# Reordered start-up of the first block: scalar and vector prologues, weight-split schedule, and buffers for the quantised tiles

A Trainium2 kernel in raw Bass, reviewed for correctness before it was run.

## The reference

~~~python
import numpy as np
import jax
import jax.numpy as jnp
def _softmax(x, axis=-1):
    return jax.nn.softmax(x, axis=axis)
def _gelu(x):
    return jax.nn.gelu(x, approximate=True)
def _silu(x):
    return jax.nn.silu(x)
def _sigmoid(x):
    return jax.nn.sigmoid(x)
def _layernorm(x, axis=-1, eps=1e-05):
    m = jnp.mean(x, axis=axis, keepdims=True)
    v = jnp.var(x, axis=axis, keepdims=True)
    return (x - m) / jnp.sqrt(v + eps)
def _scatter_add(tgt, idx, src, axis=0):
    return tgt.at[idx].add(src)
def _segment_sum(src, seg, n):
    return jax.ops.segment_sum(src, seg, n)
kernel_name = 'mk_prb_d1_jaxref_r8_49486a'
def setup_inputs(seed: int=0):
    np.random.seed(seed)
    _w = jnp.asarray
    def _L0_attn_setup():
        import jax, jax.numpy as jnp
        import numpy as np
        B, T, H, S, F, G = (2, 256, 512, 128, 1248, 6)
        GRAD_ORDER_MIN = 4
        THD = 2.5
        key = jax.random.key(seed)
        ks = jax.random.split(key, 9)
        sc = 0.02
        hidden_states = jax.random.normal(ks[0], (B, T, H), jnp.float32)
        up_w = jax.random.normal(ks[1], (S, H), jnp.float32) * sc
        gate_w = jax.random.normal(ks[2], (S, H), jnp.float32) / np.sqrt(H)
        local_point = jax.random.normal(ks[3], (S,), jnp.float32)
        local_approx_output = jax.random.normal(ks[4], (H, S), jnp.float32) * sc
        fuse_weight = jax.random.normal(ks[5], (H, S, G), jnp.float32) * sc
        discount_factor = jnp.asarray(np.cumsum(np.log(np.arange(1, G + 1, dtype=np.float64))), jnp.float32)
        ffn_gate_w = jax.random.normal(ks[6], (F, H), jnp.float32) * sc
        ffn_up_w = jax.random.normal(ks[7], (F, H), jnp.float32) * sc
        ffn_down_w = jax.random.normal(ks[8], (H, F), jnp.float32) * sc
        return {'hidden_states': hidden_states, 'up_w': up_w, 'gate_w': gate_w, 'local_point': local_point, 'local_approx_output': local_approx_output, 'fuse_weight': fuse_weight, 'discount_factor': discount_factor, 'ffn_gate_w': ffn_gate_w, 'ffn_up_w': ffn_up_w, 'ffn_down_w': ffn_down_w}
    _L0_attn_in = _L0_attn_setup()
    def _L0_ffn_setup():
        import jax, jax.numpy as jnp
        import numpy as np
        import math
        SQRT7 = math.sqrt(7.0)
        EPS = 1e-05
        def int4_quant(x):
            beta = jnp.mean(jnp.abs(x), axis=-1, keepdims=True)
            x_q = jnp.clip(jnp.round(x * SQRT7 / (beta + EPS)), -8, 7)
            return x_q * (beta * SQRT7) / SQRT7
        def int8_quant(x):
            gamma = jnp.max(jnp.abs(x), axis=-1, keepdims=True)
            x_q = jnp.clip(jnp.round(x * 127.0 / (gamma + EPS)), -128, 127)
            return x_q * gamma / 127.0
        def bitlinear(x, w, scale):
            w_mean = jnp.mean(jnp.abs(w))
            w_q = jnp.clip(jnp.round(w / (w_mean + EPS)), -1.0, 1.0)
            w_eff = w_q * w_mean * scale
            return jnp.einsum('...i,oi->...o', x, w_eff)
        key = jax.random.key(seed)
        ks = jax.random.split(key, 4)
        H, I = (512, 1376)
        B, S = (2, 256)
        x = jax.random.normal(ks[0], (B, S, H), dtype=jnp.float32)
        w_gate = jax.random.uniform(ks[1], (I, H), jnp.float32, -1.0, 1.0) / np.sqrt(H)
        w_up = jax.random.uniform(ks[2], (I, H), jnp.float32, -1.0, 1.0) / np.sqrt(H)
        w_down = jax.random.uniform(ks[3], (H, I), jnp.float32, -1.0, 1.0) / np.sqrt(I)
        ones = jnp.ones((1,), jnp.float32)
        return {'x': x, 'w_gate': w_gate, 'w_up': w_up, 'w_down': w_down, 's_gate': ones, 's_up': ones, 's_down': ones}
    _L0_ffn_in = _L0_ffn_setup()
    _d = {'L0_attn_hidden_states': _L0_attn_in['hidden_states'], 'L0_attn_up_w': _L0_attn_in['up_w'], 'L0_attn_gate_w': _L0_attn_in['gate_w'], 'L0_attn_local_point': _L0_attn_in['local_point'], 'L0_attn_local_approx_output': _L0_attn_in['local_approx_output'], 'L0_attn_fuse_weight': _L0_attn_in['fuse_weight'], 'L0_attn_discount_factor': _L0_attn_in['discount_factor'], 'L0_attn_ffn_gate_w': _L0_attn_in['ffn_gate_w'], 'L0_attn_ffn_up_w': _L0_attn_in['ffn_up_w'], 'L0_attn_ffn_down_w': _L0_attn_in['ffn_down_w'], 'L0_ffn_w_gate': _L0_ffn_in['w_gate'], 'L0_ffn_w_up': _L0_ffn_in['w_up'], 'L0_ffn_w_down': _L0_ffn_in['w_down'], 'L0_ffn_s_gate': _L0_ffn_in['s_gate'], 'L0_ffn_s_up': _L0_ffn_in['s_up'], 'L0_ffn_s_down': _L0_ffn_in['s_down']}
    _x0 = _d['L0_attn_hidden_states']
    _d['L0_attn_hidden_states'] = jax.random.normal(jax.random.fold_in(jax.random.key(seed), 1), (2, 1024, 512), dtype=_x0.dtype)
    del _x0
    return _d
def reference(L0_attn_hidden_states, L0_attn_up_w, L0_attn_gate_w, L0_attn_local_point, L0_attn_local_approx_output, L0_attn_fuse_weight, L0_attn_discount_factor, L0_attn_ffn_gate_w, L0_attn_ffn_up_w, L0_attn_ffn_down_w, L0_ffn_w_gate, L0_ffn_w_up, L0_ffn_w_down, L0_ffn_s_gate, L0_ffn_s_up, L0_ffn_s_down):
    def _L0_attn_ref(hidden_states, up_w, gate_w, local_point, local_approx_output, fuse_weight, discount_factor, ffn_gate_w, ffn_up_w, ffn_down_w):
        import jax, jax.numpy as jnp
        import numpy as np
        B, T, H, S, F, G = (2, 256, 512, 128, 1248, 6)
        GRAD_ORDER_MIN = 4
        THD = 2.5
        approx_up = hidden_states @ up_w.T
        gate_pre = hidden_states @ gate_w.T
        delta = gate_pre - local_point
        neg_factor = jnp.where(delta > 0, 1.0, -1.0).astype(hidden_states.dtype)
        delta_abs = jnp.abs(delta)
        log_delta = jnp.log(delta_abs)
        keep = (delta_abs <= THD).astype(hidden_states.dtype)
        approx_out = approx_up @ local_approx_output.T
        for idx in range(G):
            m = idx + 1
            dterm = jnp.exp(log_delta * m - discount_factor[idx])
            if m % 2 == 1:
                dterm = dterm * neg_factor
            tmp = dterm * approx_up
            if m > GRAD_ORDER_MIN:
                tmp = tmp * keep
            approx_out = approx_out + tmp @ fuse_weight[:, :, idx].T
        ffn_out = jax.nn.silu(hidden_states @ ffn_gate_w.T) * (hidden_states @ ffn_up_w.T) @ ffn_down_w.T
        return approx_out + ffn_out
    def _L0_ffn_ref(x, w_gate, w_up, w_down, s_gate, s_up, s_down):
        import jax, jax.numpy as jnp
        import numpy as np
        import math
        SQRT7 = math.sqrt(7.0)
        EPS = 1e-05
        def int4_quant(x):
            beta = jnp.mean(jnp.abs(x), axis=-1, keepdims=True)
            x_q = jnp.clip(jnp.round(x * SQRT7 / (beta + EPS)), -8, 7)
            return x_q * (beta * SQRT7) / SQRT7
        def int8_quant(x):
            gamma = jnp.max(jnp.abs(x), axis=-1, keepdims=True)
            x_q = jnp.clip(jnp.round(x * 127.0 / (gamma + EPS)), -128, 127)
            return x_q * gamma / 127.0
        def bitlinear(x, w, scale):
            w_mean = jnp.mean(jnp.abs(w))
            w_q = jnp.clip(jnp.round(w / (w_mean + EPS)), -1.0, 1.0)
            w_eff = w_q * w_mean * scale
            return jnp.einsum('...i,oi->...o', x, w_eff)
        xq = int4_quant(x)
        gate = bitlinear(xq, w_gate, s_gate)
        up = bitlinear(xq, w_up, s_up)
        gate = jnp.square(jax.nn.relu(gate))
        inter = int8_quant(up * gate)
        return bitlinear(inter, w_down, s_down)
    x = L0_attn_hidden_states
    xn = _layernorm(x, axis=-1)
    x = x + _L0_attn_ref(xn, L0_attn_up_w, L0_attn_gate_w, L0_attn_local_point, L0_attn_local_approx_output, L0_attn_fuse_weight, L0_attn_discount_factor, L0_attn_ffn_gate_w, L0_attn_ffn_up_w, L0_attn_ffn_down_w) + _L0_ffn_ref(xn, L0_ffn_w_gate, L0_ffn_w_up, L0_ffn_w_down, L0_ffn_s_gate, L0_ffn_s_up, L0_ffn_s_down)
    return x
_drawn_inputs = setup_inputs
def setup_inputs(seed=0):
    import zlib
    import numpy as np
    out = dict(_drawn_inputs(seed))
    spreads = {}
    factors = {'L0_attn_local_approx_output': 2.74,
     'L0_attn_ffn_gate_w': 4.188,
     'L0_attn_ffn_up_w': 4.097,
     'L0_attn_ffn_down_w': 4.097}
    for name, (base, spread) in spreads.items():
        noise = np.random.default_rng([zlib.crc32(name.encode()), seed]).standard_normal(out[name].shape)
        drawn = base * np.exp(spread * noise) if base else spread * noise
        out[name] = jnp.asarray(drawn.astype(out[name].dtype))
    for name, factor in factors.items():
        out[name] = (out[name] * factor).astype(out[name].dtype)
    return out
~~~

## The kernel before

This version passed the check below.

Parts that the change does not touch are left out, as marked.

~~~python
import concourse.bass as bass
from concourse import mybir
from concourse.alu_op_type import AluOpType as ALU
from contextlib import ExitStack
ACT = mybir.ActivationFunctionType
F32 = mybir.dt.float32
F16 = mybir.dt.float16
BF16 = mybir.dt.bfloat16
AX_X = mybir.AxisListType.X
RADD = bass.bass_isa.ReduceOp.add
P = 128
MAGIC = 12582912.0
LN_EPS = 1e-5
Q_EPS = 1e-5
SQRT7 = 7.0 ** 0.5
THD = 2.5
WS = 64.0
RING = 3
def spans(n, step):
    return [(o, min(step, n - o)) for o in range(0, n, step)]
def bass_kernel(nc, x, w_s, w_f, w_f_tail, w_poly, w_down, w_bg, w_bu, w_bd, local_point, scal, ident, out):
    TOK, H = x.shape
    S = local_point.shape[0]
    G = w_poly.shape[1] // H - 1
    F = w_down.shape[0]
    I = w_bg.shape[1]
    BLK = 512
    NB = TOK // BLK
    TT = BLK // P
    KC = H // P
    F_TILES = spans(F, P)
    NF = len(F_TILES)
    I_CHUNKS = spans(I, P)
    NI = len(I_CHUNKS)
    B_COLS = spans(I, 512)
    NC = len(B_COLS)
    NM = G + 1
    D_UNITS = NM + NF
    assert S == P and BLK <= 512 and H == 512 and G == 6
    PER_BLOCK = 1 + NF + TT * NC + TT
    assert PER_BLOCK % RING == 0
    FIRST_D = PER_BLOCK - TT
    STEADY = [("S", 0)]
    for n in range(max(NF, TT * NC)):
        STEADY += [("F", n)] * (n < NF) + [("B", n)] * (n < TT * NC)
    FIRST = [("S", 0)] + [("F", n) for n in range(NF)] + [("B", n) for n in range(TT * NC)]
    STATS = 3
    QUANT = 5
    BIT = 9
    BIT_SCALE = 7
    ctx = ExitStack()
    with ctx:
        def sb(name, shape, dt):
            return ctx.enter_context(nc.sbuf_tensor(name, shape, dt))
        def sem(name):
            return ctx.enter_context(nc.semaphore(name))
        PIECES = [KC, KC, 6]
        NPIECES = sum(PIECES)
        NS = 2
        WF = sb("w_sf_split", [P, NS + 2 * NF + 1, 1024], F16)
        WD = sb("w_d_split", [P, D_UNITS + 1, 1024], F16)
        WB = sb("w_bit", [P, 2, KC * I], BF16)
        WBD = sb("w_bit_down", [P, NI, H], BF16)
        REGION = sb("region", [P, KC * I + H], F32)
# ... lines 65 to 90 left out
        lp = sb("local_point", [P, 1], F32)
        st6 = sb("st6", [P, 6], F32)
        unused = sb("unused", [P, 1], F32)
        mv = sb("mean_var", [P, TT, 2], F32)
        ve = sb("var_eps", [P, TT], F32)
        rs = sb("rstd", [P, TT], F32)
        neghalf = sb("neg_half", [P, 1], F32)
        xabs = sb("x_abs_sum", [P, TT], F32)
        beta = sb("beta", [P, TT], F32)
        beta_e = sb("beta_eps", [P, TT], F32)
        rbeta = sb("r_beta", [P, TT], F32)
        b2 = sb("beta_sq", [P, 1], F32)
        cB = sb("prod_scale", [P, 1], F32)
# ... lines 104 to 119 left out
        bankA = [ctx.enter_context(nc.psum_tensor(f"pair_a{n}", [P, 512], F32)) for n in range(RING)]
        bankB = [ctx.enter_context(nc.psum_tensor(f"pair_b{n}", [P, 512], F32)) for n in range(RING)]
        tpX = ctx.enter_context(nc.psum_tensor("tp_x", [P, 512], F32))
        tpQ = ctx.enter_context(nc.psum_tensor("tp_q", [P, 1024], BF16))
        NQ1 = 8
        tpX_b = tpX[:, :].bitcast(BF16)
        FIRST_X = [tpX, bankA[1], bankB[1], bankA[2]]
        FIRST_XQ = [tpQ[:, 0:H], tpQ[:, H:2 * H], tpX_b[:, 0:H], tpX_b[:, H:2 * H]]
        got_x = [sem(f"got_x{s}") for s in range(2)]
        got_first = [sem(f"got_first{s}") for s in range(2)]
        got_res = [sem(f"got_res{s}") for s in range(2)]
        stored = [sem(f"stored{s}") for s in range(2)]
        got_small = sem("got_small")
        got_ident = sem("got_ident")
        got_ws = sem("got_ws")
        got_wf = [sem(f"got_wf{j}") for j in range(NF)]
        got_bit = [[sem(f"got_bit{m}_{k}") for k in range(PIECES[m])] for m in range(3)]
        got_wd = [sem(f"got_wd{n}") for n in range(3)]
        const_ready = sem("const_ready")
# ... lines 139 to 175 left out
        q8T_ready = sem("q8T_ready")
        out_v = sem("out_v")
        def x_buffer(b, t):
            if isinstance(b, int) and b == 0 and t >= 2:
                return h32[:, t - 2, :]
            return xin[:, t % 2, :]
        def w_unit(t, u, part, lo=0, n=512):
            return t[:, u, 512 * part + lo:512 * part + lo + n]
        def raw_unit(t, u, n=512):
            return t[:, u + 1, :].bitcast(F32)[:, 0:n]
        S_UNITS = [(WF, u, 512, P) for u in range(NS)]
        F_UNITS = [(WF, NS + u, KC * F_TILES[u // 2][1], P) for u in range(2 * NF)]
        UNITS = S_UNITS + F_UNITS
        U_F = NS
        D_UNIT_K = [P] * NM + [n for _, n in F_TILES]
        D_EARLY = 10
# ... lines 192 to 195 left out
        BITS = [
# ... lines 197 to 200 left out
        FREE = (D_EARLY + 1) * H
        assert KC * I <= FREE
        DOWN_CHUNKS = [(0, 3), (3, 5), (5, 7), (7, 9), (9, 10), (10, 11)]
# ... lines 204 to 214 left out
        BIT_BASE = [0, PIECES[0], PIECES[0] + PIECES[1]]
        BIT_MEANS = 4
        BIT_SCAL = [0, 1, 2]
        PREP = {}
        def plan(i, *what):
            PREP[i] = PREP.get(i, []) + list(what)
        GATE, UP, DOWN = 0, 1, 2
        for i, what in {
            1: [("sum", GATE, 0)],
            2: [("sum", GATE, 1)],
            3: [("sum", GATE, 2), ("sum", GATE, 3)],
            4: [("mean", GATE), ("round", GATE, 0), ("sum", UP, 0), ("clip", GATE, 0), ("sum", UP, 1),
                ("round", GATE, 1)],
            5: [("clip", GATE, 1), ("round", GATE, 2), ("clip", GATE, 2), ("sum", UP, 2), ("sum", UP, 3),
                ("round", GATE, 3), ("clip", GATE, 3)],
            6: [("mean", UP), ("round", UP, 0), ("sum", DOWN, 0), ("clip", UP, 0), ("sum", DOWN, 1),
                ("round", UP, 1)],
            7: [("clip", UP, 1), ("round", UP, 2), ("clip", UP, 2), ("sum", DOWN, 2), ("sum", DOWN, 3),
                ("round", UP, 3), ("clip", UP, 3)],
            8: [("sum", DOWN, 4), ("sum", DOWN, 5), ("d", 0), ("d", 1)],
            9: [("mean", DOWN), ("round", DOWN, 0), ("clip", DOWN, 0), ("d", 2), ("round", DOWN, 1), ("clip", DOWN, 1)],
            10: [("round", DOWN, 2), ("d", 3), ("clip", DOWN, 2), ("round", DOWN, 3), ("d", 4), ("clip", DOWN, 3),
                 ("round", DOWN, 4), ("d", 5), ("clip", DOWN, 4), ("round", DOWN, 5), ("clip", DOWN, 5)],
        }.items():
            if i < NF:
                plan(i, ("split", U_F + 2 * i), *what, ("split", U_F + 2 * i + 1))
            else:
                plan(i, *what)
        for u in range(6, D_UNITS):
            plan(11 + u - 6, ("d", u))
        POOL_ROUNDS = (GATE, UP, DOWN)
        POOL_D = list(range(1, D_UNITS, 2))
        def no_prep(i):
            pass
        def unit_wait(eng, n):
            if n < U_F:
                eng.wait_ge(got_ws, 16)
            else:
                eng.wait_ge(got_wf[(n - U_F) // 2], 16)
        def d_unit_wait(eng, u):
            if u < NM:
# ... lines 256 to 264 left out
        def _(sp):
            x_t = x.rearrange("(n p) h -> n p h", p=P)
            out_t = out.rearrange("(n p) h -> n p h", p=P)
            def load_x(n, s):
                sp.dma_start(xin[:, s, :], x_t[n, :, :]).then_inc(got_x[s], 16)
            def load_res(n, s):
                sp.dma_start(res[:, s, :], x_t[n, :, :]).then_inc(got_res[s], 16)
            def load_f(j):
                sp.dma_start(WF[:, NS + 2 * j + 1:NS + 2 * j + 3, :].rearrange("p u c -> p (u c)").bitcast(F32),
                             w_f[:, 1024 * j:1024 * (j + 1)]).then_inc(got_wf[j], 16)
            def load_bit(m, k):
                raw = BITS[m][k][0]
                if m == DOWN:
                    c0, c1 = DOWN_CHUNKS[k]
                    if c1 - c0 == 1:
                        sp.dma_start(raw, w_bd[P * c0:P * c0 + chunk_rows(c0), :]).then_inc(got_bit[m][k], 16)
                    else:
                        sp.dma_start(raw.rearrange("p (c h) -> p c h", h=H),
                                     w_bd[P * c0:P * c1, :].rearrange("(c p) h -> p c h", p=P)
                                     ).then_inc(got_bit[m][k], 16)
                else:
                    sp.dma_start(raw, (w_bu if m else w_bg)[P * k:P * (k + 1), :]).then_inc(got_bit[m][k], 16)
            load_x(0, 0)
            sp.dma_start(idf[:, :], ident).then_inc(got_ident, 16)
            load_x(1, 1)
            for s in range(2):
                sp.dma_start(h32[:, s, :], x_t[2 + s, :, :]).then_inc(got_first[s], 16)
            sp.dma_start(WF[:, 1:NS + 1, :].rearrange("p u c -> p (u c)").bitcast(F32), w_s).then_inc(got_ws, 16)
            sp.dma_start(sc[:, :], scal.partition_broadcast(P)).then_inc(got_small, 16)
            sp.dma_start(lp[:, :], local_point).then_inc(got_small, 16)
            load_f(0)
            load_bit(GATE, 0)
            load_f(1)
            load_bit(GATE, 1)
            load_f(2)
            load_bit(GATE, 2)
# ... lines 301 to 310 left out
            load_f(6)
            sp.wait_ge(xq_tp, TT)
            for k in range(3, PIECES[DOWN]):
                load_bit(DOWN, k)
# ... lines 315 to 317 left out
            sp.dma_start(WF[:, NS + 2 * NF - 1:NS + 2 * NF + 1, :].bitcast(F32)[:, :, 0:tail],
                         w_f_tail.rearrange("p (u c) -> p u c", u=2)).then_inc(got_wf[NF - 1], 16)
            clipped(sp, GATE, PIECES[GATE] - 1)
            sp.dma_start(WD[:, 1:NM + 1, :].rearrange("p u c -> p (u c)").bitcast(F32), w_poly).then_inc(got_wd[0], 16)
            early = (D_EARLY - NM) * P
            sp.dma_start(WD[:, NM + 1:D_EARLY + 1, :].bitcast(F32),
# ... lines 324 to 327 left out
            sp.dma_start(WD[:, D_EARLY + 1:D_UNITS, :].bitcast(F32),
                         w_down[early:(NF - 1) * P, :].rearrange("(c p) h -> p c h", p=P)).then_inc(got_wd[2], 16)
            sp.dma_start(WD[0:D_UNIT_K[-1], D_UNITS, :].bitcast(F32), w_down[(NF - 1) * P:F, :]).then_inc(got_wd[2], 16)
            load_res(0, 0)
            load_res(1, 1)
            def down(b, front):
                for t in range(TT):
                    n = b * TT + t
                    if front and t < 2:
                        sp.wait_ge(xq_tp, TT * (b + 1) + t + 1)
                        load_x(TT * (b + 1) + t + 2, t)
                    sp.wait_ge(pair_free, PER_BLOCK * b + FIRST_D + t + 1)
                    sp.dma_start(out_t[n, :, :], res[:, t % 2, :]).then_inc(stored[t % 2], 16)
                    if front or t < TT - 2:
                        sp.wait_ge(stored[t % 2], 16 * (TT // 2) * b + 16 * (t // 2 + 1))
                        load_res(n + 2, t % 2)
            def next_x(b):
                for t in range(2):
                    sp.wait_ge(xq_tp, TT * b + t + 3)
                    load_x(TT * (b + 1) + t, t)
            with sp.Fori(0, NB - 2) as b:
# ... lines 349 to 352 left out
            for s in range(2):
                sp.wait_ge(stored[s], TOK // P // 2 * 16)
        @block.gpsimd
        def _(pool):
            pool.wait_ge(const_ready, 1)
            def rstd(n, t):
                pool.wait_ge(stats_v, STATS * n + STATS)
                nc.gpsimd.tensor_tensor(rs[:, t:t + 1], ve[:, t:t + 1], neghalf[:, :], ALU.pow).then_inc(rstd_ready, 1)
            def term_lo(b, m):
                pool.wait_ge(t_hi_ready, NM * b + m + 1)
                nc.gpsimd.tensor_tensor(t_lo[:, m, :], t32[:, m % 2, :], t_hi[:, m, :],
                                        ALU.subtract).then_inc(t_lo_ready, 1)
            def f_lo(b, j):
                rows = F_TILES[j][1]
                pool.wait_ge(h_hi_ready, NF * b + j + 1)
                nc.gpsimd.tensor_tensor(h_lo[0:rows, j, :], h32[0:rows, j % 2, :], h_hi[0:rows, j, :],
                                        ALU.subtract).then_inc(h_lo_ready, 1)
# ... lines 370 to 383 left out
                raw, _, rows = BITS[m][k]
                pool.wait_ge(bit_mean, BIT_MEANS * (m + 1))
                nc.gpsimd.tensor_scalar(raw, raw, rw[0:rows, m:m + 1], MAGIC, ALU.mult,
                                        ALU.add).then_inc(bit_round[m], 1)
            def up(b, order, prep):
                for i, (kind, n) in enumerate(order):
                    prep(i)
                    if kind == "S":
                        for m in range(NM):
                            term_lo(b, m)
                    elif kind == "F":
                        f_lo(b, n)
            def prep(i):
                for what, *n in PREP.get(i, []):
                    if what == "sum" and n[1] == PIECES[n[0]] - 1:
                        bit_total(n[0])
                    elif what == "round" and n[0] in POOL_ROUNDS:
                        bit_rounding(*n)
                    elif what == "d" and n[0] in POOL_D:
                        d_scale(*n)
# ... lines 404 to 413 left out
        def _(act):
            def front_abs(b, t):
                n = b * TT + t
                act.wait_ge(xn_ready, n + 1)
                if isinstance(b, int) and b == 0:
                    unused = t_hi[:, t, :]
                else:
                    act.wait_ge(xq_tp, n - 1)
                    unused = xq[:, t % 2, :]
                nc.scalar.activation(unused, x_buffer(b, t), ACT.Abs,
                                     accum_out=xabs[:, t:t + 1]).then_inc(xabs_ready, 1)
            def front_hi(b, t):
                n = b * TT + t
                act.wait_ge(x_tp, n + 1)
                bank = FIRST_X[t] if isinstance(b, int) and b == 0 else tpX
                nc.scalar.copy(xT_hi[:, :, P * t:P * (t + 1)],
                               bank[:, :].rearrange("p (k t) -> p k t", k=KC)).then_inc(xhi_ready, 1)
            def front_q(b, t):
                if isinstance(b, int) and b == 0:
                    bank = FIRST_XQ[t]
                    act.wait_ge(xq_tp, t // 2 * 2 + 2)
                else:
                    bank = tpQ[:, 0:KC * P]
                    act.wait_ge(xq_tp, b * TT + t + 1)
                nc.scalar.copy(xqT[:, :, P * t:P * (t + 1)],
                               bank.rearrange("p (k t) -> p k t", k=KC)).then_inc(xqT_ready, 1)
            def split_hi(n):
                tensor, u, cols, rows = UNITS[n]
                unit_wait(act, n)
                if n:
                    act.wait_ge(w_lo, n)
                nc.scalar.mul(w_unit(tensor, u, 0, 0, cols)[0:rows, :], raw_unit(tensor, u, cols)[0:rows, :],
                              WS).then_inc(w_hi, 1)
            def d_hi(u):
                d_unit_wait(act, u)
                if u:
                    act.wait_ge(wd_lo, u)
                rows = D_UNIT_K[u]
                if u in POOL_D:
                    act.wait_ge(wd_scaled, POOL_D.index(u) + 1)
                    nc.scalar.copy(w_unit(WD, u, 0)[0:rows, :], raw_unit(WD, u)[0:rows, :]).then_inc(wd_hi, 1)
                else:
                    nc.scalar.mul(w_unit(WD, u, 0)[0:rows, :], raw_unit(WD, u)[0:rows, :], WS).then_inc(wd_hi, 1)
            def bit_sum(m, k):
                raw, dst, rows = BITS[m][k]
                n = BIT_BASE[m] + k
                act.wait_ge(got_bit[m][k], 16)
                if n == NPIECES - 1:
                    act.wait_ge(tail_zero, 1)
                nc.scalar.activation(dst, raw, ACT.Abs, accum_out=wabs[0:rows, n:n + 1]).then_inc(bit_abs, 1)
            def bit_rounding(m, k):
                raw, _, rows = BITS[m][k]
                act.wait_ge(bit_mean, BIT_MEANS * (m + 1))
                nc.scalar.activation(raw, raw, ACT.Copy, bias=MAGIC,
                                     scale=rw[0:rows, m:m + 1]).then_inc(bit_round[m], 1)
            def terms(b):
                for m in range(NM):
                    act.wait_ge(term_ready, NM * b + m + 1)
                    nc.scalar.copy(t_hi[:, m, :], t32[:, m % 2, :]).then_inc(t_hi_ready, 1)
            def f_gate(b, j, i):
                rows = F_TILES[j][1]
                act.wait_ge(pair_ready, PER_BLOCK * b + i + 1)
                nc.scalar.activation(half[0:rows, i % RING, 0:BLK], bankA[i % RING][0:rows, 0:BLK], ACT.Silu,
                                     scale=1.0 / WS).then_inc(half_ready, 1)
            def f_hi(b, j, i):
                rows = F_TILES[j][1]
                act.wait_ge(pair_free, PER_BLOCK * b + i + 1)
                nc.scalar.copy(h_hi[0:rows, j, :], h32[0:rows, j % 2, :]).then_inc(h_hi_ready, 1)
            def b_gate(b, n, i):
                c = n % NC
                cols = B_COLS[c][1]
                act.wait_ge(pair_ready, PER_BLOCK * b + i + 1)
                nc.scalar.activation(half[:, i % RING, 0:cols], bankA[i % RING][:, 0:cols], ACT.Relu,
                                     scale=wsc[:, 0:1]).then_inc(relu_ready, 1)
                act.wait_ge(relu_ready, TT * NC * b + n + 1)
                nc.scalar.activation(half[:, i % RING, 0:cols], half[:, i % RING, 0:cols],
                                     ACT.Square).then_inc(half_ready, 1)
            def b_round(b, t):
                act.wait_ge(bit_v, BIT * (b * TT + t) + BIT_SCALE)
                nc.scalar.activation(prod, prod, ACT.Copy, bias=MAGIC, scale=qs[:, 0:1]).then_inc(q8_round, 1)
            def up(b, order, prep):
                due = None
                for i, (kind, n) in enumerate(order):
                    prep(i)
                    if kind == "S":
                        terms(b)
                    elif kind == "F":
                        f_gate(b, n, i)
                        if due is not None:
                            b_round(b, due)
                            due = None
                        f_hi(b, n, i)
# ... lines 506 to 513 left out
            def down(b, front):
                for t in range(TT):
                    n = b * TT + t
                    act.wait_ge(q8_tp, n + 1)
                    nc.scalar.copy(q8T[:, 0:NQ1, :], tpX_b.rearrange("p (c t) -> p c t", t=P))
                    nc.scalar.copy(q8T[:, NQ1:NI - 1, :],
# ... lines 520 to 522 left out
                    if front:
                        front_abs(b + 1, t)
                        front_hi(b + 1, t)
                        front_q(b + 1, t)
            act.wait_ge(got_ident, 16)
            nc.scalar.copy(idb[:, :], idf[:, :]).then_inc(idb_ready, 1)
            front_hi(0, 0)
            split_hi(0)
            front_hi(0, 1)
            split_hi(1)
            for t in range(2, TT):
                front_hi(0, t)
            for t in range(TT):
                front_abs(0, t)
                if t < 2:
                    split_hi(U_F + t)
            act.wait_ge(expo_ready, 2)
            nc.scalar.activation(ratio[:, :], expo[:, :], ACT.Exp).then_inc(ratio_ready, 1)
            def prep(i):
                for what, *n in PREP.get(i, []):
                    if what == "split":
                        split_hi(*n)
                    elif what == "d":
                        d_hi(*n)
                    elif what == "sum":
                        bit_sum(*n)
                    elif what == "round" and n[0] not in POOL_ROUNDS:
                        bit_rounding(*n)
                if i == 2:
                    for t in range(TT):
                        front_q(0, t)
            up(0, FIRST, prep)
            with act.Fori(0, NB - 1) as b:
                down(b, True)
                up(b + 1, STEADY, no_prep)
            down(NB - 1, False)
        @block.vector
        def _(dve):
            def front_stats(b, t):
                n = b * TT + t
                one = slice(t, t + 1)
                def step(k, ins):
                    ins.then_inc(stats_v, 1)
                    dve.wait_ge(stats_v, STATS * n + k)
                if not (isinstance(b, int) and b == 0):
# ... lines 568 to 575 left out
                nc.vector.tensor_scalar_add(ve[:, one], mv[:, t, 1:2], LN_EPS).then_inc(stats_v, 1)
            def front_xn(b, t):
                xt = x_buffer(b, t)
                dve.wait_ge(rstd_ready, b * TT + t + 1)
                nc.vector.tensor_scalar(xt, xt, mv[:, t, 0:1], rs[:, t:t + 1], ALU.subtract,
                                        ALU.mult).then_inc(xn_ready, 1)
            def front_quant(b, t):
                n = b * TT + t
                one = slice(t, t + 1)
                tmp = t32[:, t % 2, :]
                def step(k, ins):
                    ins.then_inc(quant_v, 1)
                    dve.wait_ge(quant_v, QUANT * n + k)
                dve.wait_ge(xabs_ready, n + 1)
                nc.vector.tensor_scalar_mul(beta[:, one], xabs[:, one], 1.0 / H)
                step(1, nc.vector.tensor_scalar(beta_e[:, one], xabs[:, one], 1.0 / H, Q_EPS, ALU.mult, ALU.add))
                step(2, nc.vector.reciprocal(rbeta[:, one], beta_e[:, one]))
                step(3, nc.vector.tensor_scalar(tmp, x_buffer(b, t), rbeta[:, one], SQRT7, ALU.mult, ALU.mult))
                step(4, nc.vector.tensor_scalar(tmp, tmp, MAGIC, MAGIC - 8.0, ALU.add, ALU.max))
                if isinstance(b, int) and b == 0 and t >= 2:
                    dve.wait_ge(xq_tp, t - 1)
                nc.vector.tensor_scalar(xq[:, t % 2, :], tmp, MAGIC + 7.0, MAGIC, ALU.min,
                                        ALU.subtract).then_inc(quant_v, 1)
            def front_lo(b, t):
                dve.wait_ge(xhi_ready, b * TT + t + 1)
                part = xT_hi[:, :, P * t:P * (t + 1)]
                bank = FIRST_X[t] if isinstance(b, int) and b == 0 else tpX
                nc.vector.tensor_tensor(xT_lo[:, :, P * t:P * (t + 1)],
                                        bank[:, :].rearrange("p (k t) -> p k t", k=KC), part,
                                        ALU.subtract).then_inc(xlo_ready, 1)
            def split_lo(n):
                tensor, u, cols, rows = UNITS[n]
                dve.wait_ge(w_hi, n + 1)
                nc.vector.scalar_tensor_tensor(w_unit(tensor, u, 1, 0, cols)[0:rows, :],
                                               raw_unit(tensor, u, cols)[0:rows, :], WS,
                                               w_unit(tensor, u, 0, 0, cols)[0:rows, :],
                                               ALU.mult, ALU.subtract).then_inc(w_lo, 1)
            def d_lo(u):
                rows = D_UNIT_K[u]
# ... lines 615 to 618 left out
            def bit_means(m):
                one = slice(m, m + 1)
                count = I * H
                def step(k, ins):
                    ins.then_inc(bit_mean, 1)
                    dve.wait_ge(bit_mean, BIT_MEANS * m + k)
                dve.wait_ge(bit_tot, m + 1)
# ... lines 626 to 632 left out
            def bit_clipping(m, k):
                raw, dst, _ = BITS[m][k]
                dve.wait_ge(bit_round[m], k + 1)
                nc.vector.tensor_scalar(dst, raw, MAGIC, 1.0, ALU.subtract, ALU.min).then_inc(bit_clip, 1)
                dve.wait_ge(bit_clip, 2 * (BIT_BASE[m] + k) + 1)
                nc.vector.tensor_scalar_max(dst, dst, -1.0).then_inc(bit_clip, 1)
            def terms(b, i):
                a, g = bankA[i % RING], bankB[i % RING]
                free = PER_BLOCK * b + i + 1
                dve.wait_ge(pair_ready, free)
                nc.vector.tensor_scalar_mul(t32[:, 0, :], a[:, :], 1.0 / WS).then_inc(term_ready, 1)
                nc.vector.tensor_scalar(delta[:, :], g[:, :], 1.0 / WS, lp[:, 0:1], ALU.mult,
                                        ALU.subtract).then_inc(pair_free, 1)
                dve.wait_ge(pair_free, free)
                for m in range(1, NM):
                    if m == 5:
                        dve.wait_ge(term_ready, NM * b + m)
                        nc.vector.scalar_tensor_tensor(delta[:, :], delta[:, :], THD, delta[:, :], ALU.is_le,
                                                       ALU.mult).then_inc(keep_v, 1)
                        dve.wait_ge(keep_v, 2 * b + 1)
                        nc.vector.scalar_tensor_tensor(delta[:, :], delta[:, :], -THD, delta[:, :], ALU.is_ge,
                                                       ALU.mult).then_inc(keep_v, 1)
# ... lines 655 to 661 left out
            def f_product(b, j, i):
                rows = F_TILES[j][1]
                dve.wait_ge(half_ready, half_count(b, i))
                if j >= 2:
                    dve.wait_ge(h_lo_ready, NF * b + j - 1)
                nc.vector.scalar_tensor_tensor(h32[0:rows, j % 2, :], bankB[i % RING][0:rows, :], 1.0 / WS,
                                               half[0:rows, i % RING, :], ALU.mult, ALU.mult).then_inc(pair_free, 1)
# ... lines 669 to 678 left out
            def b_scale(b, t):
                def step(k, ins):
                    ins.then_inc(bit_v, 1)
                    dve.wait_ge(bit_v, BIT * (b * TT + t) + k)
                bt = beta[:, t:t + 1]
# ... lines 684 to 692 left out
            def b_store(b, t):
                base = BIT * (b * TT + t)
                dve.wait_ge(q8_round, b * TT + t + 1)
                nc.vector.tensor_scalar(q8[:, t, :], prod, MAGIC, 127.0, ALU.subtract, ALU.min).then_inc(bit_v, 1)
                dve.wait_ge(bit_v, base + 8)
                nc.vector.tensor_scalar_max(q8[:, t, :], q8[:, t, :], -128.0).then_inc(bit_v, 1)
            def up(b, order, prep):
                for i, (kind, n) in enumerate(order):
                    prep(i)
                    if kind == "S":
                        terms(b, i)
                    elif kind == "F":
                        f_product(b, n, i)
                    else:
                        if n % NC == 0 and n > 0:
                            b_store(b, n // NC - 1)
                            dve.wait_ge(bit_v, BIT * (b * TT + n // NC) - 1)
                        b_product(b, n, i)
                b_store(b, TT - 1)
            def down(b, is_front):
                for t in range(TT):
# ... lines 714 to 722 left out
                    nc.vector.scalar_tensor_tensor(res[:, t % 2, :], bankA[i % RING][:, :], 1.0 / WS,
                                                   res[:, t % 2, :], ALU.mult, ALU.add).then_inc(out_v, 1)
                    dve.wait_ge(out_v, n + 1)
                    nc.vector.scalar_tensor_tensor(res[:, t % 2, :], bankB[i % RING][:, :], od[:, t:t + 1],
                                                   res[:, t % 2, :], ALU.mult, ALU.add).then_inc(pair_free, 1)
            nc.vector.memset(neghalf[:, :], -0.5).then_inc(const_ready, 1)
            for t in range(TT + 2):
                if t < TT:
                    front_stats(0, t)
                if 1 <= t <= TT:
                    front_xn(0, t - 1)
                if t >= 2:
                    front_lo(0, t - 2)
                    if t < 4:
                        split_lo(t - 2)
            dve.wait_ge(got_small, 32)
            nc.vector.tensor_scalar_mul(expo[:, 0:1], sc[:, 3:4], -1.0).then_inc(expo_ready, 1)
            nc.vector.tensor_tensor(expo[:, 1:G], sc[:, 3:2 + G], sc[:, 4:3 + G], ALU.subtract).then_inc(expo_ready, 1)
            front_quant(0, 0)
            split_lo(U_F)
            front_quant(0, 1)
            split_lo(U_F + 1)
            front_quant(0, 2)
            front_quant(0, 3)
            dve.wait_ge(ratio_ready, 1)
            def prep(i):
                for what, *n in PREP.get(i, []):
                    if what == "split":
                        split_lo(*n)
                    elif what == "d" and n[0] not in POOL_D:
                        d_lo(*n)
                    elif what == "mean":
                        bit_means(*n)
# ... lines 756 to 763 left out
        def _(pe):
            def split_product(bank, w, xx, ks, last_of_all=True, first=True):
                for k in ks:
                    for wp, xp in ((0, 0), (0, 1), (1, 0)):
# ... lines 768 to 773 left out
            def free(b, i):
                if not (isinstance(b, int) and PER_BLOCK * b + i < RING):
                    pe.wait_ge(pair_free, PER_BLOCK * b + i - RING + 1)
            def x_transposes(b, t):
                n = b * TT + t
                pe.wait_ge(xn_ready, n + 1)
                bank = tpX
                if isinstance(b, int) and b == 0:
                    bank = FIRST_X[t]
                for k in range(KC):
                    ins = nc.tensor.transpose(bank[:, P * k:P * (k + 1)], x_buffer(b, t)[:, P * k:P * (k + 1)],
                                              idf[:, :])
                ins.then_inc(x_tp, 1)
            def xq_transposes(b, t):
                pe.wait_ge(quant_v, QUANT * (b * TT + t) + QUANT)
                bank = FIRST_XQ[t] if isinstance(b, int) and b == 0 else tpQ[:, 0:KC * P]
                for k in range(KC):
                    ins = nc.tensor.transpose(bank[:, P * k:P * (k + 1)], xq[:, t % 2, P * k:P * (k + 1)], idb[:, :])
                ins.then_inc(xq_tp, 1)
            def s_pair(b, i):
                free(b, i)
                pe.wait_ge(xlo_ready, TT * (b + 1))
                pe.wait_ge(w_lo, U_F)
                split_product(bankA[i % RING][:, :], lambda q, k: w_unit(WF, 0, q, P * k, P), xT, range(KC))
                split_product(bankB[i % RING][:, :], lambda q, k: w_unit(WF, 1, q, P * k, P), xT,
                              range(KC)).then_inc(pair_ready, 1)
            def f_pair(b, j, i, first_use):
                n = F_TILES[j][1]
                free(b, i)
                if first_use:
                    pe.wait_ge(w_lo, U_F + 2 * j + 2)
                split_product(bankA[i % RING][0:n, :], lambda q, k: w_unit(WF, NS + 2 * j, q, n * k, n), xT, range(KC))
                split_product(bankB[i % RING][0:n, :], lambda q, k: w_unit(WF, NS + 2 * j + 1, q, n * k, n), xT,
                              range(KC)).then_inc(pair_ready, 1)
            def b_pair(b, m, i, first_use):
# ... lines 809 to 811 left out
                if m == 0:
                    pe.wait_ge(xqT_ready, TT * (b + 1))
                    if first_use:
                        clipped(pe, UP, PIECES[UP] - 1)
                for side, bank in ((0, bankA[i % RING]), (1, bankB[i % RING])):
                    for k in range(KC):
                        ins = nc.tensor.matmul(bank[:, 0:n], xqT[:, k, P * t:P * (t + 1)],
                                               WB[:, side, I * k + o:I * k + o + n],
                                               start=(k == 0), stop=(k == KC - 1))
                ins.then_inc(pair_ready, 1)
            def up(b, order, first_use):
                for i, (kind, n) in enumerate(order):
# ... lines 824 to 832 left out
            def down(b, front, first_use=False):
                for t in range(TT):
# ... lines 835 to 845 left out
                    if t == 0:
                        pe.wait_ge(t_lo_ready, NM * (b + 1))
                    bank = bankA[i % RING][:, :]
                    for u in range(NM):
                        if first_use and t == 0:
                            pe.wait_ge(wd_lo, u + 1)
                        split_product(bank, act_part, w_part, [u], last_of_all=False, first=(u == 0))
                    pe.wait_ge(bit_v, BIT * n + BIT)
                    if front or t == 0:
                        pe.wait_ge(xlo_ready, n + TT)
                        pe.wait_ge(xqT_ready, n + TT)
                    for c, (o, kk) in enumerate(I_CHUNKS):
                        to = tpX_b[0:kk, P * c:P * (c + 1)] if c < NQ1 else tpQ[0:kk, P * (c - NQ1):P * (c - NQ1 + 1)]
                        ins = nc.tensor.transpose(to, q8[:, t, o:o + kk], idb[:, :])
                    ins.then_inc(q8_tp, 1)
                    if t == 0:
                        pe.wait_ge(h_lo_ready, NF * (b + 1))
                    for u in range(NM, D_UNITS):
                        if first_use and t == 0:
                            pe.wait_ge(wd_lo, u + 1)
                        split_product(bank, act_part, w_part, [u], last_of_all=(u == D_UNITS - 1), first=False)
                    pe.wait_ge(q8T_ready, n + 1)
                    if front:
                        x_transposes(b + 1, t)
# ... lines 870 to 887 left out
def kernel(**inputs):
# ... lines 889 to 894 left out
    B, T, H = x.shape
    KC = H // P
# ... lines 897 to 901 left out
    F = gate.shape[2]
# ... lines 903 to 921 left out
    args = [nc.dram_tensor(n, a.shape, mybir.dt.from_np(a.dtype), kind="ExternalInput").ap()
            for n, a in arrays.items()]
    args.append(nc.dram_tensor("y", (B * T, H), F32, kind="ExternalOutput").ap())
# ... lines 925 to 928 left out
~~~

## The change

The change shortens the start of block 0. The scalars arrive earlier on their own semaphore, the Exp and a first Silu run before the bulk of the ACT work, and the norm, transpose and split steps are interleaved so that the first matmul pair can begin after one weight unit. The quantised tiles 2 and 3 of block 0 borrow `h_lo`, so DVE no longer waits for PE between quantisations. The weight splits and sums that stood before the first two F pairs move into the gaps of the Taylor-term loop.

~~~diff
--- before.py
+++ after.py
@@ -93,8 +93,9 @@
         unused = sb("unused", [P, 1], F32)
         mv = sb("mean_var", [P, TT, 2], F32)
         ve = sb("var_eps", [P, TT], F32)
         rs = sb("rstd", [P, TT], F32)
+        warm = sb("warm", [P, 1], F32)
         neghalf = sb("neg_half", [P, 1], F32)
         xabs = sb("x_abs_sum", [P, TT], F32)
         beta = sb("beta", [P, TT], F32)
         beta_e = sb("beta_eps", [P, TT], F32)
@@ -128,9 +129,10 @@
         got_x = [sem(f"got_x{s}") for s in range(2)]
         got_first = [sem(f"got_first{s}") for s in range(2)]
         got_res = [sem(f"got_res{s}") for s in range(2)]
         stored = [sem(f"stored{s}") for s in range(2)]
-        got_small = sem("got_small")
+        got_scalars = sem("got_scalars")
+        got_lp = sem("got_local_point")
         got_ident = sem("got_ident")
         got_ws = sem("got_ws")
         got_wf = [sem(f"got_wf{j}") for j in range(NF)]
         got_bit = [[sem(f"got_bit{m}_{k}") for k in range(PIECES[m])] for m in range(3)]
@@ -178,8 +180,12 @@
         def x_buffer(b, t):
             if isinstance(b, int) and b == 0 and t >= 2:
                 return h32[:, t - 2, :]
             return xin[:, t % 2, :]
+        def xq_buffer(b, t):
+            if isinstance(b, int) and b == 0 and t >= 2:
+                return h_lo[:, t, :].bitcast(BF16)
+            return xq[:, t % 2, :]
         def w_unit(t, u, part, lo=0, n=512):
             return t[:, u, 512 * part + lo:512 * part + lo + n]
         def raw_unit(t, u, n=512):
             return t[:, u + 1, :].bitcast(F32)[:, 0:n]
@@ -219,11 +225,9 @@
         def plan(i, *what):
             PREP[i] = PREP.get(i, []) + list(what)
         GATE, UP, DOWN = 0, 1, 2
         for i, what in {
-            1: [("sum", GATE, 0)],
-            2: [("sum", GATE, 1)],
-            3: [("sum", GATE, 2), ("sum", GATE, 3)],
+            3: [("xq", 0), ("xq", 1), ("sum", GATE, 2), ("xq", 2), ("xq", 3), ("sum", GATE, 3)],
             4: [("mean", GATE), ("round", GATE, 0), ("sum", UP, 0), ("clip", GATE, 0), ("sum", UP, 1),
                 ("round", GATE, 1)],
             5: [("clip", GATE, 1), ("round", GATE, 2), ("clip", GATE, 2), ("sum", UP, 2), ("sum", UP, 3),
                 ("round", GATE, 3), ("clip", GATE, 3)],
@@ -235,17 +239,19 @@
             9: [("mean", DOWN), ("round", DOWN, 0), ("clip", DOWN, 0), ("d", 2), ("round", DOWN, 1), ("clip", DOWN, 1)],
             10: [("round", DOWN, 2), ("d", 3), ("clip", DOWN, 2), ("round", DOWN, 3), ("d", 4), ("clip", DOWN, 3),
                  ("round", DOWN, 4), ("d", 5), ("clip", DOWN, 4), ("round", DOWN, 5), ("clip", DOWN, 5)],
         }.items():
-            if i < NF:
+            if 3 <= i < NF:
                 plan(i, ("split", U_F + 2 * i), *what, ("split", U_F + 2 * i + 1))
             else:
                 plan(i, *what)
+        TERM_PREP = {2: [("split", U_F + 2)], 3: [("split", U_F + 3)], 4: [("sum", GATE, 0)],
+                     5: [("split", U_F + 4)], 6: [("split", U_F + 5), ("sum", GATE, 1)]}
         for u in range(6, D_UNITS):
             plan(11 + u - 6, ("d", u))
         POOL_ROUNDS = (GATE, UP, DOWN)
         POOL_D = list(range(1, D_UNITS, 2))
-        def no_prep(i):
+        def no_prep(steps):
             pass
         def unit_wait(eng, n):
             if n < U_F:
                 eng.wait_ge(got_ws, 16)
@@ -285,14 +291,14 @@
                 else:
                     sp.dma_start(raw, (w_bu if m else w_bg)[P * k:P * (k + 1), :]).then_inc(got_bit[m][k], 16)
             load_x(0, 0)
             sp.dma_start(idf[:, :], ident).then_inc(got_ident, 16)
+            sp.dma_start(sc[:, :], scal.partition_broadcast(P)).then_inc(got_scalars, 16)
             load_x(1, 1)
             for s in range(2):
                 sp.dma_start(h32[:, s, :], x_t[2 + s, :, :]).then_inc(got_first[s], 16)
             sp.dma_start(WF[:, 1:NS + 1, :].rearrange("p u c -> p (u c)").bitcast(F32), w_s).then_inc(got_ws, 16)
-            sp.dma_start(sc[:, :], scal.partition_broadcast(P)).then_inc(got_small, 16)
-            sp.dma_start(lp[:, :], local_point).then_inc(got_small, 16)
+            sp.dma_start(lp[:, :], local_point).then_inc(got_lp, 16)
             load_f(0)
             load_bit(GATE, 0)
             load_f(1)
             load_bit(GATE, 1)
@@ -386,16 +392,18 @@
                 nc.gpsimd.tensor_scalar(raw, raw, rw[0:rows, m:m + 1], MAGIC, ALU.mult,
                                         ALU.add).then_inc(bit_round[m], 1)
             def up(b, order, prep):
                 for i, (kind, n) in enumerate(order):
-                    prep(i)
+                    prep(PREP.get(i, []))
                     if kind == "S":
                         for m in range(NM):
+                            if prep is not no_prep:
+                                prep(TERM_PREP.get(m, []))
                             term_lo(b, m)
                     elif kind == "F":
                         f_lo(b, n)
-            def prep(i):
-                for what, *n in PREP.get(i, []):
+            def prep(steps):
+                for what, *n in steps:
                     if what == "sum" and n[1] == PIECES[n[0]] - 1:
                         bit_total(n[0])
                     elif what == "round" and n[0] in POOL_ROUNDS:
                         bit_rounding(*n)
@@ -465,10 +473,12 @@
                 raw, _, rows = BITS[m][k]
                 act.wait_ge(bit_mean, BIT_MEANS * (m + 1))
                 nc.scalar.activation(raw, raw, ACT.Copy, bias=MAGIC,
                                      scale=rw[0:rows, m:m + 1]).then_inc(bit_round[m], 1)
-            def terms(b):
+            def terms(b, prep):
                 for m in range(NM):
+                    if prep is not no_prep:
+                        prep(TERM_PREP.get(m, []))
                     act.wait_ge(term_ready, NM * b + m + 1)
                     nc.scalar.copy(t_hi[:, m, :], t32[:, m % 2, :]).then_inc(t_hi_ready, 1)
             def f_gate(b, j, i):
                 rows = F_TILES[j][1]
@@ -493,11 +503,11 @@
                 nc.scalar.activation(prod, prod, ACT.Copy, bias=MAGIC, scale=qs[:, 0:1]).then_inc(q8_round, 1)
             def up(b, order, prep):
                 due = None
                 for i, (kind, n) in enumerate(order):
-                    prep(i)
+                    prep(PREP.get(i, []))
                     if kind == "S":
-                        terms(b)
+                        terms(b, prep)
                     elif kind == "F":
                         f_gate(b, n, i)
                         if due is not None:
                             b_round(b, due)
@@ -525,33 +535,36 @@
                         front_hi(b + 1, t)
                         front_q(b + 1, t)
             act.wait_ge(got_ident, 16)
             nc.scalar.copy(idb[:, :], idf[:, :]).then_inc(idb_ready, 1)
+            act.wait_ge(expo_ready, 2)
+            nc.scalar.activation(ratio[:, :], expo[:, :], ACT.Exp).then_inc(ratio_ready, 1)
+            act.wait_ge(const_ready, 1)
+            nc.scalar.activation(warm[:, :], neghalf[:, :], ACT.Silu)
+            front_abs(0, 0)
             front_hi(0, 0)
             split_hi(0)
             front_hi(0, 1)
+            front_abs(0, 1)
+            front_hi(0, 2)
+            front_abs(0, 2)
+            front_hi(0, 3)
             split_hi(1)
-            for t in range(2, TT):
-                front_hi(0, t)
-            for t in range(TT):
-                front_abs(0, t)
-                if t < 2:
-                    split_hi(U_F + t)
-            act.wait_ge(expo_ready, 2)
-            nc.scalar.activation(ratio[:, :], expo[:, :], ACT.Exp).then_inc(ratio_ready, 1)
-            def prep(i):
-                for what, *n in PREP.get(i, []):
+            front_abs(0, 3)
+            split_hi(U_F)
+            split_hi(U_F + 1)
+            def prep(steps):
+                for what, *n in steps:
                     if what == "split":
                         split_hi(*n)
                     elif what == "d":
                         d_hi(*n)
                     elif what == "sum":
                         bit_sum(*n)
+                    elif what == "xq":
+                        front_q(0, *n)
                     elif what == "round" and n[0] not in POOL_ROUNDS:
                         bit_rounding(*n)
-                if i == 2:
-                    for t in range(TT):
-                        front_q(0, t)
             up(0, FIRST, prep)
             with act.Fori(0, NB - 1) as b:
                 down(b, True)
                 up(b + 1, STEADY, no_prep)
@@ -591,11 +604,9 @@
                 step(1, nc.vector.tensor_scalar(beta_e[:, one], xabs[:, one], 1.0 / H, Q_EPS, ALU.mult, ALU.add))
                 step(2, nc.vector.reciprocal(rbeta[:, one], beta_e[:, one]))
                 step(3, nc.vector.tensor_scalar(tmp, x_buffer(b, t), rbeta[:, one], SQRT7, ALU.mult, ALU.mult))
                 step(4, nc.vector.tensor_scalar(tmp, tmp, MAGIC, MAGIC - 8.0, ALU.add, ALU.max))
-                if isinstance(b, int) and b == 0 and t >= 2:
-                    dve.wait_ge(xq_tp, t - 1)
-                nc.vector.tensor_scalar(xq[:, t % 2, :], tmp, MAGIC + 7.0, MAGIC, ALU.min,
+                nc.vector.tensor_scalar(xq_buffer(b, t), tmp, MAGIC + 7.0, MAGIC, ALU.min,
                                         ALU.subtract).then_inc(quant_v, 1)
             def front_lo(b, t):
                 dve.wait_ge(xhi_ready, b * TT + t + 1)
                 part = xT_hi[:, :, P * t:P * (t + 1)]
@@ -635,17 +646,19 @@
                 dve.wait_ge(bit_round[m], k + 1)
                 nc.vector.tensor_scalar(dst, raw, MAGIC, 1.0, ALU.subtract, ALU.min).then_inc(bit_clip, 1)
                 dve.wait_ge(bit_clip, 2 * (BIT_BASE[m] + k) + 1)
                 nc.vector.tensor_scalar_max(dst, dst, -1.0).then_inc(bit_clip, 1)
-            def terms(b, i):
+            def terms(b, i, prep):
                 a, g = bankA[i % RING], bankB[i % RING]
                 free = PER_BLOCK * b + i + 1
                 dve.wait_ge(pair_ready, free)
                 nc.vector.tensor_scalar_mul(t32[:, 0, :], a[:, :], 1.0 / WS).then_inc(term_ready, 1)
                 nc.vector.tensor_scalar(delta[:, :], g[:, :], 1.0 / WS, lp[:, 0:1], ALU.mult,
                                         ALU.subtract).then_inc(pair_free, 1)
                 dve.wait_ge(pair_free, free)
                 for m in range(1, NM):
+                    if prep is not no_prep:
+                        prep(TERM_PREP.get(m, []))
                     if m == 5:
                         dve.wait_ge(term_ready, NM * b + m)
                         nc.vector.scalar_tensor_tensor(delta[:, :], delta[:, :], THD, delta[:, :], ALU.is_le,
                                                        ALU.mult).then_inc(keep_v, 1)
@@ -697,11 +710,11 @@
                 dve.wait_ge(bit_v, base + 8)
                 nc.vector.tensor_scalar_max(q8[:, t, :], q8[:, t, :], -128.0).then_inc(bit_v, 1)
             def up(b, order, prep):
                 for i, (kind, n) in enumerate(order):
-                    prep(i)
+                    prep(PREP.get(i, []))
                     if kind == "S":
-                        terms(b, i)
+                        terms(b, i, prep)
                     elif kind == "F":
                         f_product(b, n, i)
                     else:
                         if n % NC == 0 and n > 0:
@@ -725,29 +738,32 @@
                     dve.wait_ge(out_v, n + 1)
                     nc.vector.scalar_tensor_tensor(res[:, t % 2, :], bankB[i % RING][:, :], od[:, t:t + 1],
                                                    res[:, t % 2, :], ALU.mult, ALU.add).then_inc(pair_free, 1)
             nc.vector.memset(neghalf[:, :], -0.5).then_inc(const_ready, 1)
-            for t in range(TT + 2):
-                if t < TT:
-                    front_stats(0, t)
-                if 1 <= t <= TT:
-                    front_xn(0, t - 1)
-                if t >= 2:
-                    front_lo(0, t - 2)
-                    if t < 4:
-                        split_lo(t - 2)
-            dve.wait_ge(got_small, 32)
+            front_stats(0, 0)
+            dve.wait_ge(got_scalars, 16)
             nc.vector.tensor_scalar_mul(expo[:, 0:1], sc[:, 3:4], -1.0).then_inc(expo_ready, 1)
             nc.vector.tensor_tensor(expo[:, 1:G], sc[:, 3:2 + G], sc[:, 4:3 + G], ALU.subtract).then_inc(expo_ready, 1)
+            for t in range(1, TT):
+                front_stats(0, t)
+                front_xn(0, t - 1)
+            front_lo(0, 0)
+            front_xn(0, TT - 1)
+            front_lo(0, 1)
+            split_lo(0)
+            front_lo(0, 2)
+            front_lo(0, 3)
+            split_lo(1)
             front_quant(0, 0)
             split_lo(U_F)
             front_quant(0, 1)
             split_lo(U_F + 1)
             front_quant(0, 2)
             front_quant(0, 3)
             dve.wait_ge(ratio_ready, 1)
-            def prep(i):
-                for what, *n in PREP.get(i, []):
+            dve.wait_ge(got_lp, 16)
+            def prep(steps):
+                for what, *n in steps:
                     if what == "split":
                         split_lo(*n)
                     elif what == "d" and n[0] not in POOL_D:
                         d_lo(*n)
@@ -787,15 +803,16 @@
             def xq_transposes(b, t):
                 pe.wait_ge(quant_v, QUANT * (b * TT + t) + QUANT)
                 bank = FIRST_XQ[t] if isinstance(b, int) and b == 0 else tpQ[:, 0:KC * P]
                 for k in range(KC):
-                    ins = nc.tensor.transpose(bank[:, P * k:P * (k + 1)], xq[:, t % 2, P * k:P * (k + 1)], idb[:, :])
+                    ins = nc.tensor.transpose(bank[:, P * k:P * (k + 1)], xq_buffer(b, t)[:, P * k:P * (k + 1)], idb[:, :])
                 ins.then_inc(xq_tp, 1)
             def s_pair(b, i):
                 free(b, i)
                 pe.wait_ge(xlo_ready, TT * (b + 1))
-                pe.wait_ge(w_lo, U_F)
+                pe.wait_ge(w_lo, 1)
                 split_product(bankA[i % RING][:, :], lambda q, k: w_unit(WF, 0, q, P * k, P), xT, range(KC))
+                pe.wait_ge(w_lo, 2)
                 split_product(bankB[i % RING][:, :], lambda q, k: w_unit(WF, 1, q, P * k, P), xT,
                               range(KC)).then_inc(pair_ready, 1)
             def f_pair(b, j, i, first_use):
                 n = F_TILES[j][1]
~~~

## The check

The check is the build for the chip, then a run in the instruction-level simulator with its race detector on. The run must end, and the outputs must be finite and agree with the reference within bounds. The ways it can end:

A. it passes
B. a data race: two accesses to the same memory (SBUF, PSUM or DRAM) that nothing orders, a PSUM bank conflict among them
C. a semaphore race: a wait that different increments can meet, or an increment or clear that is not ordered with a wait and can change what the wait sees
D. deadlock or hang: instructions wait on each other for ever, whether the build finds the cycle, the simulator stops, or the run times out
E. NaN or inf turns up in an output or on the way
F. wrong values: finite, but they differ from the reference by more than the check allows
G. a read of memory that was never written or still holds another tile's data, or an access out of bounds
H. the build refuses the kernel: no space, an operand or instruction that the hardware rules do not allow, or a check of the builder such as low-precision accumulation
I. the chip stops the program with an error

## The review, before the run

Sizes used: NF = 10, NM = 7, TT = 4, U_F = 2, PER_BLOCK = 27. In `FIRST`, i = 0 is S, i = 1..10 are F0..F9, and i = 11..22 are the B pairs.

**Borrowed `h_lo` (least trust).** In block 0, `xq_buffer` returns `h_lo[:, t, :].bitcast(BF16)` for t = 2, 3.
- DVE writes it in `front_quant`. PE reads it after `quant_v` reaches 15 and 20.
- The next writer is Pool, in `f_lo(0, 2)` and `f_lo(0, 3)`. `f_lo(0, 0)` and `f_lo(0, 1)` touch other slots.
- `f_lo(0, 2)` waits `h_hi_ready` >= 3, which comes from ACT's `f_hi` at i = 3. ACT first runs `PREP[3]`, where `front_q(0, 2)` waits `xq_tp` >= 4, so all four transposes are done.
- Shape and width match: 512 two-byte elements. Values -8..7 are exact in bf16.
- Sharing bytes with the raw bit weights is implausible. `h_lo[:, 2]` is filled at i = 3 and lives until the down phase, while those weights are still being summed and rounded at i = 4..10.

**Removed `xq_tp` wait.** `xq[:, 0]` and `xq[:, 1]` each get one quantised tile in block 0. In block 1, `front_abs` waits `xq_tp` >= n - 1, which is 3 and 4. The scratch `tmp` alternates two slots, and the `quant_v` steps order its reuse.

**Prologue cycle hunt.**
- ACT: Exp, Silu, abs0, hi0, split0, hi1, abs1, hi2, abs2, hi3, split1, abs3, split2, split3.
- DVE: stats0, expo, stats1–3 with xn0–2, lo0, xn3, lo1, split0, lo2, lo3, split1, quant0, split2, quant1, split3, quant2, quant3.
- `expo` needs only a DMA. lo0 needs hi0, and xn3 waits for no ACT step but hi0, through lo0 before it, so hi3 can proceed.
- `split_hi(1)` needs `w_lo` 1, which DVE reaches after lo1. lo2 and lo3 need hi2 and hi3, which ACT issues before split1.
- `split_hi(2)` and `split_hi(3)` need `w_lo` 2 and 3, and DVE's order supplies them. There is no cycle.

**Term loop.** `TERM_PREP` gives units 4, 5, 6, 7 at m = 2, 3, 5, 6.
- At m = 2, ACT's `split_hi(4)` waits `w_lo` 4, reached in the prologue. DVE's `split_lo(4)` waits `w_hi` 5, which ACT reaches after copying term 1, already produced.
- The other m repeat this pattern. `PREP[3]` continues at unit 8, and `PREP[9]` ends at unit 21, the last of 22.
- Each split overwrites the slot that held the previous unit's raw data, and `act.wait_ge(w_lo, n)` still guards it.
- Steady blocks pass `no_prep`, which skips both tables.

**`s_pair`.** `w_lo` >= 1 covers unit 0 for bank A, and `w_lo` >= 2 covers unit 1 for bank B. Split 1 writes slot 1 and never slot 0, so PE may read unit 0 while it runs. `xlo_ready` >= 4 still frees bankA[1], bankB[1] and bankA[2] before F0 and F1.

**PSUM.** `front_lo` waits `xhi_ready`, so ACT and DVE do not read one bank together. The transposes of xq tiles 2 and 3 reuse tpX. They wait for quantisation, which DVE issues after every `front_lo`. `front_q` still waits for both halves of a bank. `b_pair` and the down phase still wait `xqT_ready`.

**Moved `front_q`.** `xq_tp` 4 depends on nothing that ACT does after the wait. PE's F2 needs `w_lo` 8, which the term loop provides.

**X buffers.** `xin` reloads wait `xq_tp`, which implies quant, abs and the earlier transposes. `h32` is overwritten by `f_product` only after ACT's `front_abs` in program order.

**Small semaphores.** `got_scalars` and `got_lp` each take one DMA of 16, and DVE waits on both before first use. `const_ready` orders the Silu's read of `neghalf`. `warm` is never read.

**Sums.** `bit_abs` keeps the order GATE 0, 1, 2, 3, so Pool's `bit_total` count still fits.

**Build.** `warm` adds one tiny allocation. Unseen aliases and an SBUF that looks fairly full are the remaining risk.

Chances: A 89, B 4, C 1, D 2, E 0.5, F 1, G 1, H 1, I 0.5.

Forecast: A

## The result

The version passed the check.

## Why

**Borrowed `h_lo` slots.** In block 0, tiles 2 and 3 are quantised into `h_lo[:, t, :].bitcast(BF16)`.
- PE reads them after `pe.wait_ge(quant_v, QUANT * (b * TT + t) + QUANT)`, which is 15 and 20.
- The next writers are Pool's `f_lo(0, 2)` and `f_lo(0, 3)`, which wait `h_hi_ready` >= 3 and 4.
- The third increment comes from ACT's `f_hi` at i = 3. ACT first runs `PREP[3]`, where `front_q(0, 2)` waits `xq_tp` >= 2 // 2 * 2 + 2 = 4. All four xq transposes are therefore done before Pool writes slot 2 or 3.

Borrowing slots 0 and 1 instead would have lost this chain, because `f_lo(0, 0)` follows `f_hi` at i = 1, before any `front_q`. The order would then rest on where PE issues its transposes, which is in left-out lines.

**Dropped wait.** `dve.wait_ge(xq_tp, t - 1)` protected `xq[:, t % 2, :]` from a second write. In block 0 each `xq` slot now gets one quantised tile. Dropping the wait while still writing `xq` for tiles 2 and 3 would have left DVE's write unordered against PE's read.

**Prologue order.** ACT has `front_hi(0, 3)` before `split_hi(1)`. DVE has `front_xn(0, TT - 1)` before `front_lo(0, 1)`, `split_lo(0)` and `split_lo(1)`. `front_hi(0, 3)` needs `x_tp` 4, which needs `xn_ready` 4, and DVE supplies that without waiting for `split_hi(1)`.

The slip to fear is `front_xn(0, TT - 1)` placed after `split_lo(1)`. DVE would stop before that, at `front_lo(0, 3)`, waiting for `xhi_ready` 4. ACT would stand at `front_hi(0, 3)`, the step that raises it, waiting through PE for the `xn_ready` that DVE had not yet reached.

**Term loop.** DVE's loop starts at m = 1, and the keys of `TERM_PREP` are 2 to 6, so no step is lost.
- Units 4, 5, 6 and 7 run in order on both engines, and `PREP[3]` resumes at unit 8.
- A split under a key of 0 would have run on ACT and not on DVE, which breaks the `w_lo` count.
- The weights for units 4 to 7 come from `load_f(1)` and `load_f(2)`, issued with no wait in the printed part of SP's stream.

**Weight split and `s_pair`.** Unit 0's halves live in slot 0 and unit 1's in slot 1. PE may therefore read unit 0 after `pe.wait_ge(w_lo, 1)` while unit 1 is split. Without `pe.wait_ge(w_lo, 2)`, the second product could read unit 1 unfinished.

**Small loads.** `got_scalars` and `got_lp` carry one DMA each. Keeping one shared semaphore with an early wait of 16 would have let increments from either DMA meet that wait.

**Not settled.** The declaration of `h_lo`, the PE prologue and most of PE's `up` are left out. The passing run speaks for them; the printed lines do not. None of the slips above was run, and nothing shown measures whether the start became shorter.

## On a chip

The pass does not show how much time the new order saves, nor how closely the chip's Exp and Silu match the simulator's. The Trainium skill's page "ScalarE: Activation LUTs" says that these functions come from tables that are not fp32-exact and gives up to 165 ULP measured for exp; no chip run is shown.

## The review in hindsight

The forecast was right. The deciding step was following `xq_tp` 4 through `front_q(0, 2)` in `PREP[3]` to `f_hi` at i = 3 and on to Pool's `f_lo(0, 2)`. That closed the one new reuse of a buffer across engines. Listing the ACT and DVE prologues in order settled the deadlock question between those two engines; PE's own order is in left-out lines.

One line was loose: "`h32` is overwritten by `f_product` only after ACT's `front_abs` in program order". The two run on different engines, so program order alone orders nothing. A link in the printed lines is `dve.wait_ge(xabs_ready, n + 1)` in `front_quant`, which DVE passes for all four tiles before any `f_product`. PE also reads `h32` in `x_transposes`, which the line does not mention. That read is covered because `front_lo(0, 2)` and `front_lo(0, 3)` on DVE wait for ACT's copies, and those wait for `x_tp`.

The argument that `h_lo` shares no bytes with the raw bit weights was an inference from lifetimes. It was made for slot 2 alone (slot 3 is filled at i = 4, after GATE piece 0 has been clipped), and it could not rule out every alias in the left-out lines.

## What to carry to other kernels

When a start-up phase borrows a buffer that a later stage fills, find the first later write of each borrowed slot and follow the semaphore chain back to the last borrowed read, counting real values. When two engines' prologues are reordered, write both orders side by side and check that each wait is met by something the other engine reaches without needing the waiter to get past that wait. When an early wait needs only one of two DMAs, give each its own semaphore: the Trainium skill's page "DMA: Bandwidth & Descriptors" says that increments of two DMAs in flight on one semaphore can satisfy a wait before the first has landed.
